# Feed-forward phase: the last two transpose/copy/down groups and the final residual add of each tile deferred into the next tile's trip on the tensor, scalar and vector engines

A Trainium2 kernel in raw Bass, reviewed for correctness before it was run.

## The reference

~~~python
import numpy as np
import jax
import jax.numpy as jnp
def _softmax(x, axis=-1):
    return jax.nn.softmax(x, axis=axis)
def _gelu(x):
    return jax.nn.gelu(x, approximate=True)
def _silu(x):
    return jax.nn.silu(x)
def _sigmoid(x):
    return jax.nn.sigmoid(x)
def _layernorm(x, axis=-1, eps=1e-05):
    m = jnp.mean(x, axis=axis, keepdims=True)
    v = jnp.var(x, axis=axis, keepdims=True)
    return (x - m) / jnp.sqrt(v + eps)
def _scatter_add(tgt, idx, src, axis=0):
    return tgt.at[idx].add(src)
def _segment_sum(src, seg, n):
    return jax.ops.segment_sum(src, seg, n)
kernel_name = 'mk_flamingo_gated_d1_seqx_r8_c1f298'
def setup_inputs(seed: int=0):
    np.random.seed(seed)
    _w = jnp.asarray
    def _rec_inputs():
        import jax
        import jax.numpy as jnp
        _rk = jax.random.key(seed)
        x = 7.22e-05 + 1 * jax.random.normal(jax.random.fold_in(_rk, 1), (32, 64, 256), jnp.float32)
        _lenS = 64 - jax.random.randint(jax.random.fold_in(_rk, 7), (32,), 0, max(1, 64 // 4) + 1, jnp.int32)
        _lenS2 = 64 - jax.random.randint(jax.random.fold_in(_rk, 8), (32,), 0, max(1, 64 // 4) + 1, jnp.int32)
        _ctx_2048P = jax.random.normal(jax.random.fold_in(_rk, 11), (32, 16, 256), jnp.float32)
        _ctx_2048c = jax.random.dirichlet(jax.random.fold_in(_rk, 511), 0.3 * jnp.ones((16,), jnp.float32), (32, 64))
        _ctx_2048t = jnp.einsum('bsk,bkd->bsd', _ctx_2048c, _ctx_2048P)
        _ctx_2048t = _ctx_2048t * jax.lax.rsqrt(jnp.mean(jnp.square(_ctx_2048t)) + 1e-12) * 0.953939
        ctx_2048 = -0.000514642 + 1.00011 * (_ctx_2048t + 0.3 * jax.random.normal(jax.random.fold_in(_rk, 611), (32, 64, 256), jnp.float32))
        _g = jax.random.normal(jax.random.fold_in(_rk, 9001), (2, 1), jnp.float32)
        _g = jnp.sign(_g) * jnp.maximum(jnp.abs(_g), 1.0) + (_g == 0) * 1.0
        g_xattn = _g[0]
        g_ffn = _g[1]
        return (x, ctx_2048, g_xattn, g_ffn)
    x, ctx_2048, g_xattn, g_ffn = _rec_inputs()
    def _L0_xattn_setup():
        import jax, jax.numpy as jnp
        import numpy as np
        D_MODEL = 256
        NUM_HEADS = 16
        HEAD_DIM = D_MODEL // NUM_HEADS
        def _fq_sym(x, axis):
            s = jnp.max(jnp.abs(x), axis=axis, keepdims=True) / 127.0
            s = jnp.maximum(s, 1e-08)
            q = jnp.clip(jnp.round(x / s), -127.0, 127.0) * s
            return x + jax.lax.stop_gradient(q - x)
        def _fq_unsigned(x, axis):
            s = jnp.max(x, axis=axis, keepdims=True) / 255.0
            s = jnp.maximum(s, 1e-08)
            q = jnp.clip(jnp.round(x / s), 0.0, 255.0) * s
            return x + jax.lax.stop_gradient(q - x)
        key = jax.random.key(seed)
        ks = jax.random.split(key, 8)
        B, N, M, C = (2, 256, 64, D_MODEL)
        return {'x': jax.random.normal(ks[0], (B, N, C), jnp.float32), 'cond': jax.random.normal(ks[1], (B, M, C), jnp.float32), 'Wq': jax.random.normal(ks[2], (C, C), jnp.float32) * 0.02, 'bq': jnp.zeros((C,), jnp.float32), 'Wkv': jax.random.normal(ks[3], (C, 2 * C), jnp.float32) * 0.02, 'bkv': jnp.zeros((2 * C,), jnp.float32), 'Wp': jax.random.normal(ks[4], (C, C), jnp.float32) * 0.02, 'bp': jnp.zeros((C,), jnp.float32)}
    _L0_xattn_all = _L0_xattn_setup()
    _L0_xattn_in = {k: v for k, v in _L0_xattn_all.items() if k in ('Wq', 'bq', 'Wkv', 'bkv', 'Wp', 'bp')}
    del _L0_xattn_all
    def _L0_ffn_setup():
        import jax, jax.numpy as jnp
        import numpy as np
        E = 8
        TOP_K = 2
        H = 256
        I_MOE = 176
        I_SH = 704
        B, S = (2, 256)
        def _moe_forward(hidden_states, router_weight, gate_up_proj, down_proj, sh_gate_w, sh_up_w, sh_down_w, shared_gate_w):
            b, s, h = hidden_states.shape
            x = hidden_states.reshape(-1, h)
            shared = jnp.einsum('ti,hi->th', jax.nn.silu(x @ sh_gate_w.T) * (x @ sh_up_w.T), sh_down_w)
            logits = x @ router_weight.T
            probs = jax.nn.softmax(logits.astype(jnp.float32), axis=-1)
            top_v, top_i = jax.lax.top_k(probs, TOP_K)
            top_v = top_v / top_v.sum(axis=-1, keepdims=True)
            combine = (jax.nn.one_hot(top_i, E, dtype=top_v.dtype) * top_v[..., None]).sum(axis=1)
            out = jnp.zeros_like(x)
            for e in range(E):
                gu = x @ gate_up_proj[e].T
                gate, up = (gu[:, :I_MOE], gu[:, I_MOE:])
                cur = jax.nn.silu(gate) * up @ down_proj[e].T
                out = out + cur * combine[:, e:e + 1]
            out = out + jax.nn.sigmoid(x @ shared_gate_w.T) * shared
            return out.reshape(b, s, h)
        key = jax.random.key(seed)
        ks = jax.random.split(key, 8)
        scale = 0.02
        return {'hidden_states': jax.random.normal(ks[0], (B, S, H), dtype=jnp.float32), 'router_weight': jax.random.normal(ks[1], (E, H), dtype=jnp.float32) * scale, 'gate_up_proj': jax.random.normal(ks[2], (E, 2 * I_MOE, H), dtype=jnp.float32) * scale, 'down_proj': jax.random.normal(ks[3], (E, H, I_MOE), dtype=jnp.float32) * scale, 'sh_gate_w': jax.random.normal(ks[4], (I_SH, H), dtype=jnp.float32) * scale, 'sh_up_w': jax.random.normal(ks[5], (I_SH, H), dtype=jnp.float32) * scale, 'sh_down_w': jax.random.normal(ks[6], (H, I_SH), dtype=jnp.float32) * scale, 'shared_gate_w': jax.random.normal(ks[7], (1, H), dtype=jnp.float32) * scale}
    _L0_ffn_all = _L0_ffn_setup()
    _L0_ffn_in = {k: v for k, v in _L0_ffn_all.items() if k in ('router_weight', 'gate_up_proj', 'down_proj', 'sh_gate_w', 'sh_up_w', 'sh_down_w', 'shared_gate_w')}
    del _L0_ffn_all
    return {'x': x, 'ctx_2048': ctx_2048, 'g_xattn': g_xattn, 'g_ffn': g_ffn, 'L0_xattn_Wq': _L0_xattn_in['Wq'], 'L0_xattn_bq': _L0_xattn_in['bq'], 'L0_xattn_Wkv': _L0_xattn_in['Wkv'], 'L0_xattn_bkv': _L0_xattn_in['bkv'], 'L0_xattn_Wp': _L0_xattn_in['Wp'], 'L0_xattn_bp': _L0_xattn_in['bp'], 'L0_ffn_router_weight': _L0_ffn_in['router_weight'], 'L0_ffn_gate_up_proj': _L0_ffn_in['gate_up_proj'], 'L0_ffn_down_proj': _L0_ffn_in['down_proj'], 'L0_ffn_sh_gate_w': _L0_ffn_in['sh_gate_w'], 'L0_ffn_sh_up_w': _L0_ffn_in['sh_up_w'], 'L0_ffn_sh_down_w': _L0_ffn_in['sh_down_w'], 'L0_ffn_shared_gate_w': _L0_ffn_in['shared_gate_w']}
def reference(x, ctx_2048, g_xattn, g_ffn, L0_xattn_Wq, L0_xattn_bq, L0_xattn_Wkv, L0_xattn_bkv, L0_xattn_Wp, L0_xattn_bp, L0_ffn_router_weight, L0_ffn_gate_up_proj, L0_ffn_down_proj, L0_ffn_sh_gate_w, L0_ffn_sh_up_w, L0_ffn_sh_down_w, L0_ffn_shared_gate_w):
    import jax
    import jax.numpy as jnp
    def _L0_xattn_ref(x, cond, Wq, bq, Wkv, bkv, Wp, bp):
        import jax, jax.numpy as jnp
        import numpy as np
        D_MODEL = 256
        NUM_HEADS = 16
        HEAD_DIM = D_MODEL // NUM_HEADS
        def _fq_sym(x, axis):
            s = jnp.max(jnp.abs(x), axis=axis, keepdims=True) / 127.0
            s = jnp.maximum(s, 1e-08)
            q = jnp.clip(jnp.round(x / s), -127.0, 127.0) * s
            return x + jax.lax.stop_gradient(q - x)
        def _fq_unsigned(x, axis):
            s = jnp.max(x, axis=axis, keepdims=True) / 255.0
            s = jnp.maximum(s, 1e-08)
            q = jnp.clip(jnp.round(x / s), 0.0, 255.0) * s
            return x + jax.lax.stop_gradient(q - x)
        B, N, C = x.shape
        H, hd = (NUM_HEADS, HEAD_DIM)
        q = (x @ Wq + bq).reshape(1, B * N, H, hd)
        kv = (cond @ Wkv + bkv).reshape(1, -1, 2, H, hd)
        k, v = (kv[:, :, 0], kv[:, :, 1])
        scale = 1.0 / np.sqrt(hd).astype(np.float32)
        q = jnp.transpose(q * scale, (0, 2, 1, 3))
        k = jnp.transpose(k, (0, 2, 1, 3))
        v = jnp.transpose(v, (0, 2, 1, 3))
        q = _fq_sym(q, axis=-1)
        k = _fq_sym(k, axis=-1)
        v = _fq_sym(v, axis=2)
        attn = jnp.einsum('bhqd,bhkd->bhqk', q, k)
        attn = jax.nn.softmax(attn.astype(jnp.float32), axis=-1)
        attn = _fq_unsigned(attn, axis=-1)
        out = jnp.einsum('bhqk,bhkd->bhqd', attn, v)
        out = jnp.transpose(out, (0, 2, 1, 3)).reshape(B, N, C)
        return out @ Wp + bp
    def _L0_ffn_ref(hidden_states, router_weight, gate_up_proj, down_proj, sh_gate_w, sh_up_w, sh_down_w, shared_gate_w):
        import jax, jax.numpy as jnp
        import numpy as np
        E = 8
        TOP_K = 2
        H = 256
        I_MOE = 176
        I_SH = 704
        B, S = (2, 256)
        def _moe_forward(hidden_states, router_weight, gate_up_proj, down_proj, sh_gate_w, sh_up_w, sh_down_w, shared_gate_w):
            b, s, h = hidden_states.shape
            x = hidden_states.reshape(-1, h)
            shared = jnp.einsum('ti,hi->th', jax.nn.silu(x @ sh_gate_w.T) * (x @ sh_up_w.T), sh_down_w)
            logits = x @ router_weight.T
            probs = jax.nn.softmax(logits.astype(jnp.float32), axis=-1)
            top_v, top_i = jax.lax.top_k(probs, TOP_K)
            top_v = top_v / top_v.sum(axis=-1, keepdims=True)
            combine = (jax.nn.one_hot(top_i, E, dtype=top_v.dtype) * top_v[..., None]).sum(axis=1)
            out = jnp.zeros_like(x)
            for e in range(E):
                gu = x @ gate_up_proj[e].T
                gate, up = (gu[:, :I_MOE], gu[:, I_MOE:])
                cur = jax.nn.silu(gate) * up @ down_proj[e].T
                out = out + cur * combine[:, e:e + 1]
            out = out + jax.nn.sigmoid(x @ shared_gate_w.T) * shared
            return out.reshape(b, s, h)
        return _moe_forward(hidden_states, router_weight, gate_up_proj, down_proj, sh_gate_w, sh_up_w, sh_down_w, shared_gate_w)
    x = x + jnp.tanh(g_xattn[0]) * _L0_xattn_ref(_layernorm(x, axis=-1), ctx_2048, L0_xattn_Wq, L0_xattn_bq, L0_xattn_Wkv, L0_xattn_bkv, L0_xattn_Wp, L0_xattn_bp)
    x = x + jnp.tanh(g_ffn[0]) * _L0_ffn_ref(_layernorm(x, axis=-1), L0_ffn_router_weight, L0_ffn_gate_up_proj, L0_ffn_down_proj, L0_ffn_sh_gate_w, L0_ffn_sh_up_w, L0_ffn_sh_down_w, L0_ffn_shared_gate_w)
    return x
_drawn_inputs = setup_inputs
def setup_inputs(seed=0):
    import zlib
    import numpy as np
    out = dict(_drawn_inputs(seed))
    spreads = {'L0_xattn_bq': (0.0, 0.8), 'L0_xattn_bkv': (0.0, 0.316), 'L0_xattn_bp': (0.0, 0.1)}
    factors = {'ctx_2048': 7.561,
     'L0_xattn_Wq': 8.0,
     'L0_xattn_Wkv': 8.0,
     'L0_ffn_router_weight': 6.964,
     'L0_ffn_gate_up_proj': 6.019,
     'L0_ffn_down_proj': 6.037,
     'L0_ffn_sh_gate_w': 4.275,
     'L0_ffn_sh_up_w': 4.218,
     'L0_ffn_sh_down_w': 4.237,
     'L0_ffn_shared_gate_w': 8.0}
    for name, (base, spread) in spreads.items():
        noise = np.random.default_rng([zlib.crc32(name.encode()), seed]).standard_normal(out[name].shape)
        drawn = base * np.exp(spread * noise) if base else spread * noise
        out[name] = jnp.asarray(drawn.astype(out[name].dtype))
    for name, factor in factors.items():
        out[name] = (out[name] * factor).astype(out[name].dtype)
    return out
~~~

## The kernel before

This version passed the check below.

Parts that the change does not touch are left out, as marked.

~~~python
import concourse.bass as bass
from concourse import mybir
from contextlib import ExitStack
import math
F32 = mybir.dt.float32
BF16 = mybir.dt.bfloat16
F16 = mybir.dt.float16
U16 = mybir.dt.uint16
U8 = mybir.dt.uint8
U32 = mybir.dt.uint32
ALU = mybir.AluOpType
ACT = mybir.ActivationFunctionType
AX = mybir.AxisListType
P = 128
TOKENS = 2048
TILES = TOKENS // P
C = 256
CH = C // P
HEADS = 16
HD = C // HEADS
PAIRS = HEADS // 2
HALF = TOKENS // 2
KT = TOKENS // P
KTH = KT // 2
QUARTERS = TOKENS // 512
XPARTS = 4
UNITS = TILES * HEADS
EXPERTS = 8
I_MOE = 176
I_SH = 704
FEATS = EXPERTS * I_MOE + I_SH
CHUNK = 2 * I_MOE
CHUNKS = FEATS // CHUNK
BLOCKS = -(-FEATS // P)
LAST_BLOCK = FEATS - (BLOCKS - 1) * P
GROUPS = [(g, min(g + 4, BLOCKS)) for g in range(0, BLOCKS, 4)]
ROUND = 1.5 * 2.0 ** 23
MARK = 0x6400
MARKS = 2.0 ** 73 * (1 + MARK / 2.0 ** 23)
LN_EPS = 1e-5
Q_SCALE = 1.0 / math.sqrt(HD)
LN255 = math.log(255.0)
DVE_A, POOL_A = 6, 4
DVE_FRONT = 12
def build(nc, x, ctx_in, g_xattn, g_ffn, w_q, b_q, w_kv, b_kv, b_v_cols, w_p, b_p, w_route, w_gate, w_up, w_down, out):
    stack = ExitStack()
    with stack:
        def sb(name, shape, dt):
            return stack.enter_context(nc.sbuf_tensor(name, shape, dt))
        def pb(name, shape, dt=F32):
            return stack.enter_context(nc.psum_tensor(name, shape, dt))
        def sem(name):
            return stack.enter_context(nc.semaphore(name))
# ... lines 54 to 109 left out
        E = [sb(f"E{i}", [P, TOKENS], U16) for i in range(2)]
        PT = [sb(f"PT{i}", [P, HALF], BF16) for i in range(4)]
# ... lines 112 to 141 left out
        X = [pb(f"X{i}", [P, HALF]) for i in range(2)]
        M = [pb(f"M{i}", [P, 512]) for i in range(2)]
        TB = pb("TB", [P, 512])
        OB = pb("OB", [P, 512])
# ... lines 146 to 210 left out
        s_h = sem("h_chunk_done")
        s_ht = sem("h_turned")
        s_hc = sem("h_cols_copied")
        s_dn = sem("down_done")
        s_fi = sem("final_done")
        s_out = sem("stored")
        N_W = 6
        N_WL = 5
        N_FFW = 5
        N_PAD = 5
# ... lines 221 to 228 left out
        class Chain:
# ... lines 230 to 233 left out
            def inc(self, ins):
                self.k += 1
                ins.then_inc(self.s, 1)
            def step(self, ins, held=False):
                self.inc(ins)
                self.eng.wait_ge(self.s, self.base + self.k)
# ... lines 240 to 293 left out
        def _(pool):
# ... lines 295 to 300 left out
            pool.iota(lanes[:, :], pattern=[[1, EXPERTS]], base=0, channel_multiplier=0,
                      allow_small_or_imprecise_dtypes=True).then_inc(s_id, 1)
            for u in range(2):
                pool.memset(q_pad[u], 0.0).then_inc(s_pad, 1)
# ... lines 305 to 316 left out
            def split_k(n, u):
# ... lines 318 to 324 left out
                chain.step(pool.tensor_copy(k_pad[u][:, :, 0, :], hat))
                chain.step(pool.tensor_tensor(rest, hat, k_pad[u][:, :, 0, :], ALU.subtract), held=True)
                chain.step(pool.tensor_copy(k_pad[u][:, :, 1, :], rest))
                pool.tensor_tensor(k_pad[u][:, :, 2, :], rest, k_pad[u][:, :, 1, :], ALU.subtract).then_inc(s_kp, 1)
# ... lines 329 to 334 left out
            end_a = 3 + XPARTS + POOL_A * TILES
            def front(n):
                wait(pool, s_x1, n)
                pool.tensor_tensor(x_bias, x_all[:, n, :], b_o[:, :], ALU.add).then_inc(s_xb, 1)
# ... lines 339 to 344 left out
            pool.wait_ge(s_xs, 2 * HEADS * TILES)
            front(0)
            with pool.Fori(1, TILES) as n:
                front(n)
        @block.scalar
        def _(act):
# ... lines 351 to 368 left out
            def store_k(n):
                act.wait_ge(s_kt, n + 1)
                act.activation(k_cols[:, :, bass.ts(n, P)], OB[:, :].bitcast(BF16).rearrange(
                    "p (j n) -> p j n", j=PAIRS), ACT.Copy).then_inc(s_ke, 1)
            def stage_a(n, u, more=True):
                if more:
                    copy_turned(n + 1, 1 - u)
                store_v(n, u)
                if not isinstance(n, int) or n >= 2:
                    store_q(n - 2)
                    store_k(n - 2)
            copy_turned(0, 0)
            act.wait_ge(s_w, 16 * N_W)
            stage_a(0, 0)
            act.wait_ge(s_wl, 16 * N_WL)
            act.activation(tgates[:, :], gates[:, :], ACT.Tanh).then_inc(s_tg, 1)
            stage_a(1, 1)
            with act.Fori(1, TILES // 2 - 1) as i:
                for u in range(2):
                    stage_a(2 * i + u, u)
            stage_a(TILES - 2, 0)
            stage_a(TILES - 1, 1, False)
            for n in range(TILES - 2, TILES):
                store_q(n)
                store_k(n)
            def exp_half(t, s, half):
                U = HEADS * t + s
                j = 2 * s + half
                act.wait_ge(s_xs, 2 * U + half + 1)
                if half == 0:
                    act.wait_ge(s_bi, U + 1)
                    wait(act, s_tu, 2 * U - 2)
                act.activation(E[s % 2][:, :].bitcast(U8)[:, 2 * HALF * half:2 * HALF * (half + 1):2], X[half][:, :],
                               ACT.Exp, bias=bias[:, s % 4:s % 4 + 1], scale=s_all[:, t, s:s + 1],
                               accum_out=acc_all[:, t, j:j + 1]).then_inc(s_ex, 1)
            def store_second(t, s):
                U = HEADS * t + s
                act.wait_ge(s_tu, 2 * U + 2)
                wait(act, s_pv, 2 * U - 2)
                act.activation(PT[2 + s % 2][:, :], TB16, ACT.Copy, bias=-1024.0).then_inc(s_eb, 1)
            def attend(t, last):
                for s in range(HEADS):
                    exp_half(t, s, 1)
                    if s + 1 < HEADS or not last:
                        exp_half(*after(t, s, 1), 0)
                    store_second(t, s)
            def store_v_rows(i):
                k = 2 * i
                act.wait_ge(s_vt, k + 1)
                act.activation(v_rows[:, 4 * k:4 * k + 4, :].rearrange("p a c -> p (a c)"),
                               TB[:, :].bitcast(BF16), ACT.Copy).then_inc(s_vra, 1)
            act.wait_ge(s_mark, 2)
            store_v_rows(0)
            exp_half(0, 0, 0)
            store_v_rows(1)
            attend(0, False)
            with act.Fori(1, TILES - 1) as t:
                attend(t, False)
            attend(TILES - 1, True)
            def copy_att(n):
                act.wait_ge(s_at, n + 1)
                act.activation(att_t, TB[:, 0:C], ACT.Copy).then_inc(s_ac, 1)
            def copy_xn2(n):
                act.wait_ge(s_x2t, n + 1)
                wait(act, s_gu, CHUNKS * n)
                act.activation(xn2_t, TB[:, C:2 * C], ACT.Copy).then_inc(s_x2c, 1)
            def route(n):
                act.wait_ge(s_gap, n + 1)
                act.activation(e_gap, gap, ACT.Exp)
                act.activation(th_sh, logits[:, EXPERTS:EXPERTS + 1], ACT.Tanh, scale=0.5).then_inc(s_eg, 1)
            def tanh_chunk(n, c):
                act.wait_ge(s_gu, CHUNKS * n + c + 1)
                wait(act, s_ga, CHUNKS * n + c - 1)
                act.activation(th[c % 2], X[0][:, 512 * (c % 2):512 * (c % 2) + CHUNK], ACT.Tanh,
                               scale=0.5).then_inc(s_th, 1)
            def copy_h(n, g):
                a, b = GROUPS[g]
                rows = LAST_BLOCK if b - a == 1 else P
                act.wait_ge(s_ht, len(GROUPS) * n + g + 1)
                wait(act, s_dn, n)
                act.activation(h_cols[0:rows, a:b, :],
                               M[g % 2][0:rows, 0:P * (b - a)].rearrange(
                                   "p (b n) -> p b n", b=b - a), ACT.Copy).then_inc(s_hc, 1)
            def ffn(n, front):
                tanh_chunk(n, 0)
                tanh_chunk(n, 1)
                if front:
                    copy_att(n + 1)
                tanh_chunk(n, 2)
                copy_h(n, 0)
                tanh_chunk(n, 3)
                copy_h(n, 1)
                tanh_chunk(n, 4)
                tanh_chunk(n, 5)
                copy_h(n, 2)
                if front:
                    copy_xn2(n + 1)
                copy_h(n, 3)
                copy_h(n, 4)
                if front:
                    route(n + 1)
            copy_att(0)
            copy_xn2(0)
            route(0)
            ffn(0, True)
            with act.Fori(1, TILES - 1) as n:
                ffn(n, True)
            ffn(TILES - 1, False)
        @block.vector
        def _(dve):
            chain = Chain(dve, s_dve)
            for i in range(2):
                dve.memset(E[i][:, :].bitcast(F32), MARKS).then_inc(s_mark, 1)
            def statistics(i):
                tiles = range(i * TILES // XPARTS, (i + 1) * TILES // XPARTS)
                dve.wait_ge(s_x[i], 16)
                for n in tiles:
                    chain.inc(dve.bn_stats(stats[:, n, :], x_all[:, n, :]))
                dve.wait_ge(s_dve, chain.k)
                for n in tiles:
                    last = dve.bn_aggr(mv[:, n, :], stats[:, n, :])
                last.then_inc(s_stat, 1)
            def normalise(n, u, part=XPARTS - 1):
                dve.wait_ge(s_rstd, part + 1)
                wait(dve, s_xt, n - 1)
                dve.tensor_scalar(xn[u], x_all[:, n, :], mv[:, n, 0:1], rstd[:, n, :], ALU.subtract,
                                  ALU.mult).then_inc(s_xn, 1)
            def quantise(n, u):
                wait(dve, s_qp, n)
                dve.wait_ge(s_qkv, n + 1)
                dve.tensor_tensor(qk, X[1][:, 512 * u:512 * u + 512], b_qk[:, :], ALU.add).then_inc(s_qkb, 1)
                dve.wait_ge(s_qkb, n + 1)
                heads = qk.rearrange("p (h d) -> p h d", h=2 * HEADS)
                chain.step(dve.tensor_reduce(amax, heads, axis=AX.X, op=ALU.max,
                                             apply_absolute_value=True))
                chain.step(dve.tensor_scalar(s_all[:, n, :], amax, 1.0 / 127.0, 1e-8, ALU.mult, ALU.max))
                chain.inc(dve.tensor_scalar(nsq_all[:, n, :], s_all[:, n, 0:HEADS], -1.0, None, ALU.mult))
                chain.step(dve.reciprocal(r_step, s_all[:, n, :]))
                chain.step(dve.tensor_tensor(heads, heads, r_step.unsqueeze(2).broadcast_to(
                    [P, 2 * HEADS, HD]), ALU.mult))
                wait(dve, s_kp, n - 1)
                dve.tensor_scalar(k_int[u], qk[:, C:2 * C], ROUND, -ROUND, ALU.add, ALU.add).then_inc(s_ki, 1)
                wait(dve, s_qt, n - 1)
                dve.tensor_scalar(
                    q_pad[u][:, :, 0:3, :],
                    qk[:, 0:C].rearrange("p (h d) -> p h d", h=HEADS).unsqueeze(2).broadcast_to([P, HEADS, 3, HD]),
                    ROUND, -ROUND, ALU.add, ALU.add).then_inc(s_qp, 1)
            def v_maxima(n):
                dve.wait_ge(s_vev, n + 1)
                chain.inc(dve.tensor_reduce(v_amax_t[:, n, :], v_ch[:, :, bass.ts(n, P)], axis=AX.X, op=ALU.max,
                                            apply_absolute_value=True))
            def stage_a(n, u, more=True):
                chain.at(BASE_A + DVE_A * n)
                if more:
                    normalise(n + 2, u)
                quantise(n, u)
                v_maxima(n)
                assert chain.k == DVE_A
            statistics(0)
            dve.wait_ge(s_w, 16 * N_W)
            dve.tensor_scalar(w_qk[:, :, 0:C], w_qk[:, :, 0:C], Q_SCALE, None, ALU.mult).then_inc(s_wp, 1)
            chain.step(dve.tensor_scalar(b_qk[:, 0:C], b_qk[:, 0:C], Q_SCALE, None, ALU.mult))
            dve.wait_ge(s_stat, 1)
            normalise(0, 0, 0)
            normalise(1, 1, 0)
            for i in range(1, XPARTS):
                statistics(i)
            dve.wait_ge(s_stat, XPARTS)
            BASE_A = chain.k
            stage_a(0, 0)
            stage_a(1, 1)
            with dve.Fori(1, TILES // 2 - 1) as i:
                for u in range(2):
                    stage_a(2 * i + u, u)
            stage_a(TILES - 2, 0, False)
            stage_a(TILES - 1, 1, False)
            chain.at(BASE_A + DVE_A * TILES)
            dve.wait_ge(s_dve, chain.base)
            chain.step(dve.tensor_reduce(v_amax[:, :], v_amax_t.rearrange("p t m -> p m t"), axis=AX.X, op=ALU.max))
            chain.step(dve.tensor_scalar(v_step[:, :], v_amax[:, :], 1.0 / 127.0, 1e-8, ALU.mult, ALU.max))
            chain.step(dve.reciprocal(v_rstep[:, :], v_step[:, :]))
            for m in range(CH):
                chain.step(dve.tensor_scalar(v_ch[:, m, :], v_ch[:, m, :], v_rstep[:, m:m + 1], ROUND, ALU.mult,
                                            ALU.add))
                dve.tensor_scalar(v_ints[:, m, :], v_ch[:, m, :], -ROUND, None, ALU.add).then_inc(s_vi, 1)
            def store_v(i):
                k = 2 * i + 1
                dve.wait_ge(s_vt, k + 1)
                dve.tensor_copy(v_rows[:, 4 * k:4 * k + 4, :].rearrange("p a c -> p (a c)"),
                                OB[:, :].bitcast(BF16)).then_inc(s_vrd, 1)
            def reduce_quarter(t, s, k):
                U = HEADS * t + s
                dve.wait_ge(s_ms, QUARTERS * U + k + 1)
                dve.tensor_reduce(mx[:, s % 4, k:k + 1], M[k % 2][:, :], axis=AX.X, op=ALU.max).then_inc(s_mr, 1)
            def row_max(t, s):
                U = HEADS * t + s
                dve.wait_ge(s_mr, QUARTERS * (U + 1))
                dve.tensor_reduce(nmax[:, s % 4:s % 4 + 1], mx[:, s % 4, :], axis=AX.X, op=ALU.max).then_inc(s_nm, 1)
            def make_bias(t, s):
                U = HEADS * t + s
# ... lines 569 to 571 left out
            def store_first(t, s):
                U = HEADS * t + s
# ... lines 574 to 597 left out
                reduce_quarter(0, 1, k)
                if k == 1:
                    store_v(0)
                    store_v(1)
            row_max(0, 1)
            make_bias(0, 1)
            for k in range(QUARTERS):
                reduce_quarter(0, 2, k)
            dve.wait_ge(s_tg, 1)
            dve.tensor_scalar(b_o[:, :], b_o[:, :], tgates[:, 0:1], None, ALU.mult).then_inc(s_wp, 1)
            dve.tensor_scalar(half_tgf[:, :], tgates[:, 1:2], 0.5, None, ALU.mult).then_inc(s_wp, 1)
            chain.step(dve.tensor_scalar(o_scale[:, :], v_step[:, :], tgates[:, 0:1], None, ALU.mult))
            for m in range(CH):
                last = dve.tensor_scalar(w_o[:, m, :], w_o[:, m, :], o_scale[:, m:m + 1], None, ALU.mult)
            last.then_inc(s_wp, 1)
            attend(0, True, False)
            with dve.Fori(1, TILES - 1) as t:
                attend(t, False, False)
            attend(TILES - 1, False, True)
            copy_o(TILES - 1)
            base_c = BASE_A + DVE_A * TILES + 6
            dve.wait_ge(s_wp, 4)
            acc = acc_all[:, :, :].rearrange("p t (h e) -> p (t h) e", e=2)
            dve.wait_ge(s_ex, 2 * HEADS * TILES)
            chain.at(base_c)
            chain.step(dve.tensor_tensor(r_sum[:, :], acc[:, :, 0], acc[:, :, 1], ALU.add))
            dve.reciprocal(rinv[:, :, :].rearrange("p t h -> p (t h)"), r_sum[:, :]).then_inc(s_ri, 1)
            dve.wait_ge(s_ri, 1)
            dve.wait_ge(s_oc, TILES)
            base_c += 1
            def normalise_att(n):
                wait(dve, s_at, n)
                dve.tensor_tensor(att.rearrange("p (h d) -> p h d", h=HEADS),
                                  o_all[:, n, :].rearrange("p (h d) -> p h d", h=HEADS),
                                  rinv[:, n, :].unsqueeze(2).broadcast_to([P, HEADS, HD]),
                                  ALU.mult).then_inc(s_an, 1)
            def residual(n):
                dve.wait_ge(s_y, n + 1)
                dve.wait_ge(s_xb, n + 1)
                dve.tensor_tensor(x_all[:, n, :], OB[:, C:2 * C], x_bias, ALU.add).then_inc(s_x1, 1)
                dve.wait_ge(s_x1, n + 1)
                hold(dve)
                chain.step(dve.bn_stats(stats2, x_all[:, n, :]), held=True)
                dve.bn_aggr(mv2, stats2).then_inc(s_st2, 1)
            def normalise_x1(n):
                dve.wait_ge(s_st2, n + 1)
                dve.wait_ge(s_rs2, n + 1)
                wait(dve, s_x2t, n)
                dve.tensor_scalar(xn2, x_all[:, n, :], mv2[:, 0:1], rstd2, ALU.subtract, ALU.mult).then_inc(s_xn2, 1)
            def route(n):
                dve.wait_ge(s_lo, n + 1)
                dve.tensor_copy(logits, TB[:, 0:EXPERTS + 1]).then_inc(s_lc, 1)
                dve.wait_ge(s_lc, n + 1)
                hold(dve)
                chain.step(dve.max(top_v, logits[:, 0:EXPERTS]), held=True)
                chain.step(dve.max_index(top_i.bitcast(U32), top_v, logits[:, 0:EXPERTS]))
                chain.step(dve.tensor_copy(top_f, top_i.bitcast(U32)))
                dve.tensor_tensor(gap, top_v[:, 1:2], top_v[:, 0:1], ALU.subtract).then_inc(s_gap, 1)
                dve.wait_ge(s_eg, n + 1)
                chain.step(dve.tensor_scalar(den, e_gap, 1.0, None, ALU.add))
                chain.step(dve.reciprocal(share[:, 0:1], den))
                chain.step(dve.tensor_scalar(share[:, 1:2], e_gap, share[:, 0:1], None, ALU.mult))
                chain.step(dve.tensor_scalar(share, share, half_tgf[:, :], None, ALU.mult))
                for k in range(2):
                    chain.step(dve.tensor_scalar(pick[:, EXPERTS * k:EXPERTS * (k + 1)], lanes[:, :],
                                                 top_f[:, k:k + 1], share[:, k:k + 1], ALU.is_equal, ALU.mult))
                chain.step(dve.tensor_scalar(sig, th_sh, 0.5, 0.5, ALU.mult, ALU.add))
                chain.step(dve.tensor_tensor(comb_all[:, n, 0:EXPERTS], pick[:, 0:EXPERTS],
                                             pick[:, EXPERTS:2 * EXPERTS], ALU.add))
                dve.tensor_scalar(comb_all[:, n, EXPERTS:EXPERTS + 1], sig, half_tgf[:, :], None,
                                  ALU.mult).then_inc(s_co, 1)
            def chunk(n, c):
                G = X[0][:, 512 * (c % 2):512 * (c % 2) + CHUNK]
                Up = X[1][:, 512 * (c % 2):512 * (c % 2) + CHUNK]
                dve.wait_ge(s_th, CHUNKS * n + c + 1)
                dve.scalar_tensor_tensor(out=ga[c % 2], in0=th[c % 2], scalar=1.0, in1=G, op0=ALU.add,
                                         op1=ALU.mult).then_inc(s_ga, 1)
                dve.wait_ge(s_ga, CHUNKS * n + c + 1)
                if c == 0:
                    dve.wait_ge(s_co, n + 1)
                    wait(dve, s_ht, len(GROUPS) * n)
                for e, a, b in ([(2 * c, 0, I_MOE), (2 * c + 1, I_MOE, CHUNK)] if 2 * c < EXPERTS
                                else [(EXPERTS, 0, CHUNK)]):
                    last = dve.scalar_tensor_tensor(
                        out=h_rows[:, CHUNK * c + a:CHUNK * c + b], in0=ga[c % 2][:, a:b],
                        scalar=comb_all[:, n, e:e + 1], in1=Up[:, a:b], op0=ALU.mult, op1=ALU.mult)
                last.then_inc(s_h, 1)
            def final(n):
                dve.wait_ge(s_dn, n + 1)
                dve.tensor_tensor(x_all[:, n, :], x_all[:, n, :], OB[:, 0:C], ALU.add).then_inc(s_fi, 1)
            def ffn(n, front):
                chain.at(base_c + DVE_FRONT * (n + 1))
                chunk(n, 0)
                if front:
                    normalise_att(n + 1)
                chunk(n, 1)
                chunk(n, 2)
                if front:
                    residual(n + 1)
                chunk(n, 3)
                if front:
                    normalise_x1(n + 1)
                chunk(n, 4)
                chunk(n, 5)
                if front:
                    route(n + 1)
                    assert chain.k == DVE_FRONT, chain.k
                final(n)
            chain.at(base_c)
            normalise_att(0)
            residual(0)
            normalise_x1(0)
            route(0)
            ffn(0, True)
            with dve.Fori(1, TILES - 1) as n:
                ffn(n, True)
            ffn(TILES - 1, False)
        @block.tensor
        def _(pe):
            def turn_tile(n, u):
                pe.wait_ge(s_ctx[u], 16 * ((n - u) // 2 + 1) if isinstance(n, int) else 8 * (n - u) + 16)
                pe.wait_ge(s_xn, n + 1)
                wait(pe, s_tc, n - 1)
                for m in range(CH):
                    pe.transpose(X[0][:, 512 * u + P * m:512 * u + P * m + P], xn[u][:, bass.ts(m, P)], id_f[:, :])
                for m in range(CH):
                    last = pe.transpose(X[0][:, 512 * u + C + P * m:512 * u + C + P * m + P],
                                        ctx_tile[u][:, bass.ts(m, P)], id_f[:, :])
                last.then_inc(s_xt, 1)
            def project(n, u):
                pe.wait_ge(s_tc, n + 1)
                wait(pe, s_qkb, n - 1)
                wait(pe, s_vev, n - 1)
                for side in range(2):
                    for m in range(CH):
                        pe.matmul(X[1][:, 512 * u + C * side:512 * u + C * side + C],
                                  turned[u][:, C * side + P * m:C * side + P * m + P],
                                  w_qk[:, m, C * side:C * side + C], start=(m == 0), stop=(m == CH - 1))
                for mo in range(CH):
                    for m in range(CH):
                        last = pe.matmul(M[u][:, bass.ts(mo, P)],
                                         w_v[:, m, bass.ts(mo, P)], turned[u][:, C + P * m:C + P * m + P],
                                         start=(m == 0), stop=(m == CH - 1))
                last.then_inc(s_qkv, 1)
            def turn_pads(n, u):
                pe.wait_ge(s_qp, n + 1)
                wait(pe, s_qe, n)
                for j in range(PAIRS):
                    last = pe.transpose(TB[:, :].bitcast(BF16)[:, bass.ts(j, P)],
                                        q_pad[u][:, 2 * j:2 * j + 2, :, :].rearrange("p h r d -> p (h r d)"),
                                        id_b[:, :])
                last.then_inc(s_qt, 1)
                pe.wait_ge(s_kp, n + 1)
                wait(pe, s_ke, n)
                for j in range(PAIRS):
                    last = pe.transpose(OB[:, :].bitcast(BF16)[:, bass.ts(j, P)],
                                        k_pad[u][:, 2 * j:2 * j + 2, :, :].rearrange("p h r d -> p (h r d)"),
                                        id_b[:, :])
                last.then_inc(s_kt, 1)
            def stage_a(n, u, more=True):
                if more:
                    turn_tile(n + 1, 1 - u)
                project(n, u)
                if not isinstance(n, int) or n >= 2:
                    turn_pads(n - 2, u)
            pe.wait_ge(s_id, 5)
            pe.wait_ge(s_pad, N_PAD)
            turn_tile(0, 0)
            pe.wait_ge(s_w, 16 * N_W)
            pe.wait_ge(s_wp, 1)
            stage_a(0, 0)
            stage_a(1, 1)
            with pe.Fori(1, TILES // 2 - 1) as i:
                for u in range(2):
                    stage_a(2 * i + u, u)
            stage_a(TILES - 2, 0)
            stage_a(TILES - 1, 1, False)
            turn_pads(TILES - 2, 0)
            turn_pads(TILES - 1, 1)
            def max_scores(t, s, k):
                wait(pe, s_mr, QUARTERS * (HEADS * t + s) + k - 1)
                pe.matmul(M[k % 2][:, :], q_cols[:, s, bass.ts(t, P)], k_cols[:, s // 2, bass.ts(k, 512)],
                          start=True, stop=True).then_inc(s_ms, 1)
            def exp_scores(t, s, half):
                wait(pe, s_ex, 2 * (HEADS * t + s) + half - 1)
                for b in range(2):
                    last = pe.matmul(X[half][:, bass.ts(b, 512)], q_cols[:, s, bass.ts(t, P)],
                                     k_cols[:, s // 2, HALF * half + 512 * b:HALF * half + 512 * b + 512],
                                     start=True, stop=True)
                last.then_inc(s_xs, 1)
            def turn_ints(t, s, half):
                U = HEADS * t + s
                pe.wait_ge(s_ex, 2 * U + half + 1)
                if half == 0:
                    wait(pe, s_eb, U)
                else:
                    pe.wait_ge(s_ea, U + 1)
                for k in range(KTH):
# ... lines 796 to 799 left out
            def times_v(t, s, half):
                U = HEADS * t + s
# ... lines 802 to 843 left out
                max_scores(0, 1, k)
            pe.wait_ge(s_vi, CH)
            for k in range(4):
                bank = TB if k % 2 == 0 else OB
                wait(pe, s_vra if k % 2 == 0 else s_vrd, k // 2)
                for i in range(4):
                    for m in range(CH):
                        last = pe.transpose(bank[:, :].bitcast(BF16)[:, C * i + P * m:C * i + P * m + P],
                                            v_ints[:, m, bass.ts(4 * k + i, P)], id_b[:, :])
                last.then_inc(s_vt, 1)
            for k in range(2, QUARTERS):
                max_scores(0, 1, k)
            exp_scores(0, 1, 0)
            for k in range(QUARTERS):
                max_scores(0, 2, k)
            pe.wait_ge(s_vra, 2)
            pe.wait_ge(s_vrd, 2)
            attend(0, True, False)
            with pe.Fori(1, TILES - 1) as t:
                attend(t, False, False)
            attend(TILES - 1, False, True)
            times_v(TILES - 1, HEADS - 1, 1)
            def turn_att(n):
                pe.wait_ge(s_an, n + 1)
                wait(pe, s_x2c, n)
                wait(pe, s_lc, n)
                for m in range(CH):
                    last = pe.transpose(TB[:, bass.ts(m, P)], att[:, bass.ts(m, P)], id_f[:, :])
                last.then_inc(s_at, 1)
            def project_att(n):
                pe.wait_ge(s_ac, n + 1)
                wait(pe, s_fi, n - 1)
                for m in range(CH):
                    last = pe.matmul(OB[:, C:2 * C], att_t[:, bass.ts(m, P)], w_o[:, m, :], start=(m == 0),
                                     stop=(m == CH - 1))
                last.then_inc(s_y, 1)
            def turn_xn2(n):
                pe.wait_ge(s_xn2, n + 1)
                for m in range(CH):
                    last = pe.transpose(TB[:, C + P * m:C + P * m + P], xn2[:, bass.ts(m, P)], id_f[:, :])
                last.then_inc(s_x2t, 1)
            def route(n):
                pe.wait_ge(s_x2c, n + 1)
                for m in range(CH):
                    last = pe.matmul(TB[:, 0:EXPERTS + 1], xn2_t[:, bass.ts(m, P)], w_r[:, m, :], start=(m == 0),
                                     stop=(m == CH - 1))
                last.then_inc(s_lo, 1)
            def gate_up(n, c):
                if c == 0:
                    pe.wait_ge(s_x2c, n + 1)
                wait(pe, s_ga, CHUNKS * n + c - 1)
                wait(pe, s_h, CHUNKS * n + c - 1)
                for side in range(2):
                    for m in range(CH):
                        last = pe.matmul(X[side][:, 512 * (c % 2):512 * (c % 2) + CHUNK],
                                         xn2_t[:, bass.ts(m, P)], gu_w[:, m, side, CHUNK * c:CHUNK * (c + 1)],
                                         start=(m == 0), stop=(m == CH - 1))
                last.then_inc(s_gu, 1)
            def turn_h(n, g):
                a, b = GROUPS[g]
                done = -(-min(P * b, FEATS) // CHUNK)
                pe.wait_ge(s_h, CHUNKS * n + done)
                wait(pe, s_hc, len(GROUPS) * n + (g - 1 if g >= 2 else 0))
                if b - a == 1:
                    hold(pe)
                for k in range(a, b):
                    w = min(P, FEATS - P * k)
                    last = pe.transpose(M[g % 2][0:w, P * (k - a):P * (k - a) + P],
                                        h_rows[:, P * k:P * k + w], id_f[:, :])
                last.then_inc(s_ht, 1)
            def down(n, g, front):
                pe.wait_ge(s_hc, len(GROUPS) * n + g + 1)
                if g == 0 and front:
                    pe.wait_ge(s_x1, n + 2)
                for k in range(*GROUPS[g]):
                    w = min(P, FEATS - P * k)
                    last = pe.matmul(OB[:, 0:C], h_cols[0:w, k, :], d_w[0:w, k, :], start=(k == 0),
                                     stop=(k == BLOCKS - 1))
                if g == len(GROUPS) - 1:
                    last.then_inc(s_dn, 1)
            def ffn(n, front):
                gate_up(n, 0)
                gate_up(n, 1)
                if front:
                    turn_att(n + 1)
                gate_up(n, 2)
                if front:
                    project_att(n + 1)
                turn_h(n, 0)
                gate_up(n, 3)
                down(n, 0, front)
                turn_h(n, 1)
                gate_up(n, 4)
                down(n, 1, front)
                gate_up(n, 5)
                turn_h(n, 2)
                if front:
                    turn_xn2(n + 1)
                down(n, 2, front)
                turn_h(n, 3)
                turn_h(n, 4)
                if front:
                    route(n + 1)
                down(n, 3, front)
                down(n, 4, front)
            pe.wait_ge(s_wp, 4)
            pe.wait_ge(s_oc, TILES)
            turn_att(0)
            project_att(0)
            turn_xn2(0)
            route(0)
            pe.wait_ge(s_ffw, 16 * N_FFW)
            ffn(0, True)
            with pe.Fori(1, TILES - 1) as n:
                ffn(n, True)
            ffn(TILES - 1, False)
def kernel(**inputs):
    import numpy as np
    import concourse.bacc as bacc
    from concourse import mybir as mb
    from concourse.bass_utils import run_bass_kernel_spmd
    a = {k: np.asarray(v) for k, v in inputs.items()}
    gu = a["L0_ffn_gate_up_proj"]
    gate = np.concatenate([gu[:, :I_MOE].reshape(-1, C), a["L0_ffn_sh_gate_w"]])
    up = np.concatenate([gu[:, I_MOE:].reshape(-1, C), a["L0_ffn_sh_up_w"]])
    down = np.concatenate([a["L0_ffn_down_proj"].transpose(0, 2, 1).reshape(-1, C), a["L0_ffn_sh_down_w"].T])
    laid = {
        "x": a["x"].reshape(TILES, P, C),
        "ctx": a["ctx_2048"].reshape(TILES, P, C),
        "g_xattn": a["g_xattn"],
        "g_ffn": a["g_ffn"],
        "w_q": a["L0_xattn_Wq"],
        "b_q": a["L0_xattn_bq"],
        "w_kv": a["L0_xattn_Wkv"],
        "b_kv": a["L0_xattn_bkv"],
        "b_v_cols": a["L0_xattn_bkv"][C:].reshape(CH, P).T,
        "w_p": a["L0_xattn_Wp"],
        "b_p": a["L0_xattn_bp"],
        "w_route": np.concatenate([a["L0_ffn_router_weight"], a["L0_ffn_shared_gate_w"]]).T,
        "w_gate": gate.T.reshape(CH, P, FEATS),
        "w_up": up.T.reshape(CH, P, FEATS),
        "w_down": np.concatenate([down, np.zeros((BLOCKS * P - FEATS, C), down.dtype)]),
    }
    nc = bacc.Bacc("TRN2", target_bir_lowering=False, num_devices=1)
    arrays, args = {}, []
    for name, v in laid.items():
        arrays[f"in_{name}"] = np.ascontiguousarray(v)
        args.append(nc.dram_tensor(f"in_{name}", v.shape, mb.dt.from_np(v.dtype), kind="ExternalInput").ap())
    out = nc.dram_tensor("out_y", (TILES, P, C), mb.dt.float32, kind="ExternalOutput").ap()
    build(nc, *args, out)
    r = run_bass_kernel_spmd(nc, [arrays], core_ids=[0])
    return r.results[0]["out_y"].reshape(a["x"].shape)
~~~

## The change

The feed-forward loop is pipelined one step deeper. For each tile, groups 3 and 4 of the hidden-row transposes, their copies, their down-projection matmuls and the closing residual add run inside the next tile's trip, among its first gate/up chunks, instead of stalling the end of their own trip. The next tile's `turn_xn2` and `copy_xn2` move ahead of group 2, so routing starts earlier. The `h_rows` reuse wait is split into `5n - 2` before chunk 0 and `5n` before chunk 4, and the leftover work is drained after the last tile.

~~~diff
--- before.py
+++ after.py
@@ -448,10 +448,13 @@
                 wait(act, s_dn, n)
                 act.activation(h_cols[0:rows, a:b, :],
                                M[g % 2][0:rows, 0:P * (b - a)].rearrange(
                                    "p (b n) -> p b n", b=b - a), ACT.Copy).then_inc(s_hc, 1)
-            def ffn(n, front):
+            def ffn(n, front, back=True):
                 tanh_chunk(n, 0)
+                if back:
+                    copy_h(n - 1, 3)
+                    copy_h(n - 1, 4)
                 tanh_chunk(n, 1)
                 if front:
                     copy_att(n + 1)
                 tanh_chunk(n, 2)
@@ -459,22 +462,22 @@
                 tanh_chunk(n, 3)
                 copy_h(n, 1)
                 tanh_chunk(n, 4)
                 tanh_chunk(n, 5)
-                copy_h(n, 2)
                 if front:
                     copy_xn2(n + 1)
-                copy_h(n, 3)
-                copy_h(n, 4)
+                copy_h(n, 2)
                 if front:
                     route(n + 1)
             copy_att(0)
             copy_xn2(0)
             route(0)
-            ffn(0, True)
+            ffn(0, True, False)
             with act.Fori(1, TILES - 1) as n:
                 ffn(n, True)
             ffn(TILES - 1, False)
+            copy_h(TILES - 1, 3)
+            copy_h(TILES - 1, 4)
         @block.vector
         def _(dve):
             chain = Chain(dve, s_dve)
             for i in range(2):
@@ -674,8 +677,10 @@
                                          op1=ALU.mult).then_inc(s_ga, 1)
                 dve.wait_ge(s_ga, CHUNKS * n + c + 1)
                 if c == 0:
                     dve.wait_ge(s_co, n + 1)
+                    wait(dve, s_ht, len(GROUPS) * n - 2)
+                if c == 4:
                     wait(dve, s_ht, len(GROUPS) * n)
                 for e, a, b in ([(2 * c, 0, I_MOE), (2 * c + 1, I_MOE, CHUNK)] if 2 * c < EXPERTS
                                 else [(EXPERTS, 0, CHUNK)]):
                     last = dve.scalar_tensor_tensor(
@@ -684,14 +689,16 @@
                 last.then_inc(s_h, 1)
             def final(n):
                 dve.wait_ge(s_dn, n + 1)
                 dve.tensor_tensor(x_all[:, n, :], x_all[:, n, :], OB[:, 0:C], ALU.add).then_inc(s_fi, 1)
-            def ffn(n, front):
+            def ffn(n, front, back=True):
                 chain.at(base_c + DVE_FRONT * (n + 1))
                 chunk(n, 0)
                 if front:
                     normalise_att(n + 1)
                 chunk(n, 1)
+                if back:
+                    final(n - 1)
                 chunk(n, 2)
                 if front:
                     residual(n + 1)
                 chunk(n, 3)
@@ -701,18 +708,18 @@
                 chunk(n, 5)
                 if front:
                     route(n + 1)
                     assert chain.k == DVE_FRONT, chain.k
-                final(n)
             chain.at(base_c)
             normalise_att(0)
             residual(0)
             normalise_x1(0)
             route(0)
-            ffn(0, True)
+            ffn(0, True, False)
             with dve.Fori(1, TILES - 1) as n:
                 ffn(n, True)
             ffn(TILES - 1, False)
+            final(TILES - 1)
         @block.tensor
         def _(pe):
             def turn_tile(n, u):
                 pe.wait_ge(s_ctx[u], 16 * ((n - u) // 2 + 1) if isinstance(n, int) else 8 * (n - u) + 16)
@@ -920,11 +927,17 @@
                     last = pe.matmul(OB[:, 0:C], h_cols[0:w, k, :], d_w[0:w, k, :], start=(k == 0),
                                      stop=(k == BLOCKS - 1))
                 if g == len(GROUPS) - 1:
                     last.then_inc(s_dn, 1)
-            def ffn(n, front):
+            def ffn(n, front, back=True):
                 gate_up(n, 0)
+                if back:
+                    turn_h(n - 1, 3)
+                    turn_h(n - 1, 4)
                 gate_up(n, 1)
+                if back:
+                    down(n - 1, 3, True)
+                    down(n - 1, 4, True)
                 if front:
                     turn_att(n + 1)
                 gate_up(n, 2)
                 if front:
@@ -935,29 +948,29 @@
                 turn_h(n, 1)
                 gate_up(n, 4)
                 down(n, 1, front)
                 gate_up(n, 5)
-                turn_h(n, 2)
                 if front:
                     turn_xn2(n + 1)
+                turn_h(n, 2)
                 down(n, 2, front)
-                turn_h(n, 3)
-                turn_h(n, 4)
                 if front:
                     route(n + 1)
-                down(n, 3, front)
-                down(n, 4, front)
             pe.wait_ge(s_wp, 4)
             pe.wait_ge(s_oc, TILES)
             turn_att(0)
             project_att(0)
             turn_xn2(0)
             route(0)
             pe.wait_ge(s_ffw, 16 * N_FFW)
-            ffn(0, True)
+            ffn(0, True, False)
             with pe.Fori(1, TILES - 1) as n:
                 ffn(n, True)
             ffn(TILES - 1, False)
+            for g in (3, 4):
+                turn_h(TILES - 1, g)
+            for g in (3, 4):
+                down(TILES - 1, g, False)
 def kernel(**inputs):
     import numpy as np
     import concourse.bacc as bacc
     from concourse import mybir as mb
~~~

## The check

The check is the build for the chip, then a run in the instruction-level simulator with its race detector on. The run must end, and the outputs must be finite and agree with the reference within bounds. The ways it can end:

A. it passes
B. a data race: two accesses to the same memory (SBUF, PSUM or DRAM) that nothing orders, a PSUM bank conflict among them
C. a semaphore race: a wait that different increments can meet, or an increment or clear that is not ordered with a wait and can change what the wait sees
D. deadlock or hang: instructions wait on each other for ever, whether the build finds the cycle, the simulator stops, or the run times out
E. NaN or inf turns up in an output or on the way
F. wrong values: finite, but they differ from the reference by more than the check allows
G. a read of memory that was never written or still holds another tile's data, or an access out of bounds
H. the build refuses the kernel: no space, an operand or instruction that the hardware rules do not allow, or a check of the builder such as low-precision accumulation
I. the chip stops the program with an error

## The review, before the run

The constants are FEATS 2112, CHUNK 352, 6 chunks, 17 blocks and 5 groups. Groups 0–3 span 512 columns each and group 4 spans 64.

**`h_rows` (DVE writes, PE reads).** Chunks 0–3 write columns 0–1407. Their previous readers are groups 0–2 (columns 0–1535), covered by `wait(dve, s_ht, len(GROUPS) * n - 2)`. Chunks 4–5 wait for `5n`. In the other direction, `turn_h(n-1, 3)` and `turn_h(n-1, 4)` wait for `s_h >= 6n`. Safe.

**M banks.** Groups 3 and 4 of tile n-1 wait for `s_hc` at 5(n-1)+2 and 5(n-1)+3. Groups 0 and 1 of tile n wait for 5n. Each bank has been copied out before it is rewritten. Safe.

**`h_cols`.** `copy_h(n, 0)` waits for `s_dn >= n`, which is `down(n-1, 4)`. The deferred copies wait for n-1. Safe.

**Counts.** `s_ht`, `s_hc`, `s_dn` and `s_fi` each keep one incrementing engine and the same global order, 5, 5, 1 and 1 per tile. The drain after `ffn(TILES - 1, False)` completes them. Tile 0 uses `back=False`, and the negative or zero thresholds it gives `wait` already occur elsewhere.

**Deadlock, steady trip.**
- `down(n-1, 4)` needs `copy_h(n-1, 4)`, which needs `turn_h(n-1, 4)` after `gate_up(n, 0)`. Nothing there needs a later DVE step.
- `project_att(n+1)` needs `final(n-1)`, which needs only the earlier `down(n-1, 4)`.
- `turn_h(n, 2)` needs chunk 4, which needs `turn_h(n-1, 4)`, issued earlier in the same trip.
- No cycle found.

**TB and `xn2_t`.** `copy_xn2(n+1)` still waits for `s_gu >= 6(n+1)`. `turn_xn2` follows `gate_up(n, 5)`. Safe.

**OB accumulation.** The down group now stays open across the loop edge. No other `start=True` matmul touches OB between `down(n-1, 0)` and `down(n-1, 4)`. `project_att(n+1)` comes after the group closes, so no partial sum is lost.

**OB reuse: the least trusted place.** `final(n-1)` reads `OB[:, 0:C]` on DVE, and `down(n, 0)` overwrites it on PE. For tiles with `front`, two things order them. `project_att(n+1)` does `wait(pe, s_fi, n - 1)`, which with its argument n+1 means `s_fi >= n`. `down(n, 0, True)` also waits for `s_x1 >= n+2`, and `residual(n+1)` follows `final(n-1)` on DVE.

Tile 15 has `front=False`, so both waits vanish. DVE now runs chunk(15,0), chunk(15,1), `final(14)`, chunk(15,2). What PE has waited for before `down(15, 0, False)`:
- `gate_up(15, 2)`: `s_ga` and `s_h` at 91.
- `turn_h(15, 0)`: done = ceil(512/352) = 2, so `s_h >= 92`, and `s_hc >= 75`.
- `gate_up(15, 3)`: `s_ga` and `s_h` at 92.
- `down(15, 0)`: `s_hc >= 76`, which is `copy_h(15, 0)`. On ACT that follows `tanh_chunk(15, 2)` (`s_ga >= 91`) and waits for `s_ht` and `s_dn`, both PE counters.

`s_h = 92` is the end of chunk(15,1), one instruction before `final(14)`. The first wait covering `final(14)` is `s_h >= 93` in `turn_h(15, 1)`, after `down(15, 0)` in PE order. No PE wait on `s_fi` remains in this trip.

In the old order `final(14)` preceded chunk(15,0), so `s_h >= 92` covered it. Now PE's write of `OB[:, 0:C]` and DVE's read of the same columns are unordered. The Trainium skill's PSUM page also forbids two engines on one bank and quadrant at once without a semaphore.

By timing, the read probably finishes first: a 256-column add against four transposes, a 512-column ACT copy and `gate_up(15, 3)`. Values would then be right and only the race detector would object. A detector that judges by actual overlap would let it through.

**Numerics and shapes.** The arithmetic is unchanged, and indices such as `x_all[:, n - 1, :]` stay in range.

Chances: A 12%, B 81%, C 2%, D 2%, E 0.5%, F 1%, G 0.5%, H 0.5%, I 0.5%.

Forecast: B.

## The result

The version failed with a data race.

~~~text
PsumBankConflict: PSUM bank conflict (core 0): PE WRITE(OB) and the earlier DVE READ(OB) both use PSUM bank 7, partitions 0-31, and nothing orders them: the earlier instruction is DVE instruction #2585 and engine PE is only synchronized with DVE instructions through #2584. Two engines may not access one 2048-byte PSUM bank within the same 32-partition quadrant at the same time, reads included and whether or not their bytes overlap (here partitions 0-127 on DVE and 0-127 on PE): the bank is one single-ported RAM per partition and the hardware does not arbitrate. On trn2 the NEFF runs to completion and NRT reports TRAINIUM_NC_ERROR_TYPE_PSUM_COLLISION (NRT_EXEC_COMPLETED_WITH_ERR, code 1004), a colliding read can return corrupted data and a colliding Activation or DVE write is mostly dropped; measured for every pairing of a PE write, an Activation read or write and a DVE read or write in one block, clean across quadrants and across banks. Order the two with a semaphore wait, or put them on different banks. (neuron-cc's scheduler fences such pairs, in a pass concourse does not run; Tile serializes the accesses to each PSUM bank.)
Prior Instruction I-3225 : DVE TensorTensor wait:S[down_done]>=15 out=[dt.float32@x_all_set+3584:[[4096, 128], [1, 256]]] in=[dt.float32@x_all_set+3584:[[4096, 128], [1, 256]], dt.float32@OB_set:[[512, 128], [1, 256]]] op=AluOpType.add  update:S[final_done]++1
Current Instruction I-6757 :  PE Matmult wait:S[h_cols_copied]>=76 out=[dt.float32@OB_set:[[512, 128], [1, 256]]] in=[dt.float32@k_cols_set:[[8192, 128], [1, 256]], dt.float32@q_cols_set+3392:[[16384, 128], [1, 128]]] start_tensor_calc=True stop_tensor_calc=False tile_size=(128, 128) tile_position=(0, 0) 
~~~

## The repair

A later version passed the same check. Against the failing version:

~~~diff
--- before.py
+++ after.py
@@ -916,18 +916,20 @@
                 for k in range(a, b):
                     w = min(P, FEATS - P * k)
                     last = pe.transpose(M[g % 2][0:w, P * (k - a):P * (k - a) + P],
                                         h_rows[:, P * k:P * k + w], id_f[:, :])
                 last.then_inc(s_ht, 1)
             def down(n, g, front):
                 pe.wait_ge(s_hc, len(GROUPS) * n + g + 1)
                 if g == 0 and front:
                     pe.wait_ge(s_x1, n + 2)
+                elif g == 0:
+                    pe.wait_ge(s_fi, n)
                 for k in range(*GROUPS[g]):
                     w = min(P, FEATS - P * k)
                     last = pe.matmul(OB[:, 0:C], h_cols[0:w, k, :], d_w[0:w, k, :], start=(k == 0),
                                      stop=(k == BLOCKS - 1))
                 if g == len(GROUPS) - 1:
                     last.then_inc(s_dn, 1)
             def ffn(n, front, back=True):
                 gate_up(n, 0)
                 if back:
~~~

## Why

**The fault.** The change moved the residual add from the end of its own trip into the next one. In the vector engine's `ffn`, `if back:` followed by `final(n - 1)` now sits after `chunk(n, 1)`. That add reads `OB[:, 0:C]`. The tensor engine starts the next tile's sum in the same columns in `down(n, 0, front)`, whose first matmul has `start=(k == 0)`.

In the trips with `front`, two waits order the pair:
- `project_att(n + 1)` executes `wait(pe, s_fi, n - 1)` with its own argument n+1, so the threshold is n. That is the count after `final(n - 1)`.
- `down(n, 0, True)` executes `pe.wait_ge(s_x1, n + 2)`. That increment comes from `residual(n + 1)`, which follows `final(n - 1)` on the vector engine.

Both depend on `front`. The last trip, `ffn(TILES - 1, False)`, has neither.

**The message, counted out.** The earlier instruction waits for `S[down_done]>=15`. From `dve.wait_ge(s_dn, n + 1)` this is `final(14)`, and the offset 3584 = 14 × 256 agrees. The later one waits for `S[h_cols_copied]>=76` = 5 × 15 + 0 + 1, so it is the first matmul of `down(15, 0, False)`.

Before that matmul, the strongest vector-engine counts the tensor engine waits for are:
- `turn_h(15, 0)`: `s_h` at 6 × 15 + 2 = 92.
- `gate_up(15, 3)`: `s_ga` and `s_h` at 90 + 3 - 1 = 92.

`s_h` reaches 92 with the last instruction of `chunk(15, 1)`, directly before `final(14)`. The wait for 76 copies adds nothing: `copy_h(15, 0)` follows `tanh_chunk(15, 2)`, whose vector-engine wait is only `s_ga` at 91. This fits the tool's "only synchronized with DVE instructions through #2584" against a read at #2585. `gate_up(15, 4)` waits for 93, but it comes after `down(15, 0)`.

In the earlier version `final(14)` preceded `chunk(15, 0)` on the vector engine. The existing waits on `s_h` in the last trip therefore covered it without naming it, and moving the add removed that cover.

**The repair.** `elif g == 0:` with `pe.wait_ge(s_fi, n)` supplies the missing edge. Only `ffn(TILES - 1, False)` calls `down` with group 0 and `front` false, so n is 15. `s_fi` reaches 15 exactly when `final(14)` completes.

It cannot hang on itself. `final(14)` needs `s_dn` at 15, and `down(14, 4)` is issued earlier in the same tensor-engine trip. What the vector-engine chunks before it need from the tensor engine, directly or through the scalar engine, is also issued earlier: `gate_up(15, 0)`, `gate_up(15, 1)` and tile 14's hidden-row transposes, since `chunk(15, 0)` waits for `s_ht` at 73 and `tanh_chunk(15, 1)` follows `copy_h(14, 4)`.

This cures the fault and does not merely silence the check, because the write now waits for the completed read. The shown difference contains nothing else, and the version with it passed.

**Not settled.** The run does not show how far apart in time the two instructions fell, or whether any value was wrong. Keeping `final` ahead of `chunk(n, 0)` on the vector engine would restore the old cover (not run), but there it would wait for `down(n - 1, 4)`. That matmul now sits after `gate_up(n, 1)`, so the overlap sought would suffer.

## On a chip

It can do harm on a chip: the Trainium skill's PSUM page says that a TensorE write meeting a VectorE read in one bank and quadrant raises a collision error with status 1004 and can give the read wrong data. From the code, a tensor engine that ran ahead would also overwrite tile 14's sum before it was added. Whether the two meet in practice here is not shown; no chip run is printed.

## The review in hindsight

The review named the fault and chose the right letter. The step that decided it was to leave the looped case, where `project_att(n+1)` and `s_x1` order the pair, and list the last trip's tensor-engine waits from `gate_up(15, 2)` to `down(15, 0)` with their vector-engine counts: "`s_h = 92` is the end of chunk(15,1), one instruction before `final(14)`." The tool's #2584 against #2585 is the same gap of one instruction.

Its guess that "A detector that judges by actual overlap would let it through" did not apply. The message objects that "nothing orders them" and does not say that the two met in time.

One safe line was too short. "`final(n-1)`, which needs only the earlier `down(n-1, 4)`" leaves out `chunk(n, 1)`, which stands before it in the vector queue and needs `gate_up(n, 1)` and its tanh. Those come early enough, so the conclusion of no deadlock stands.

## What to carry to other kernels

When an instruction is moved later in its engine's queue, every wait elsewhere that covered it only through a neighbour's semaphore must be checked again at the new place. Check peeled first and last trips separately: a flag such as `front` can drop the very waits that order a buffer's reuse in the loop body. For each reuse of a PSUM bank, find the writer's wait and compare its number with the count reached just before and just after the last reader; one instruction short already leaves the two unordered.
